# A change to a kernel

A Trainium2 kernel in raw Bass. Each change is traced through the code before it is run; then its result is given, and at the end why.

## The inputs

The reference program's inputs, by name, type and shape:

~~~text
L0_attn_x: float32 [4, 512, 512]
L0_attn_qkv: float32 [512, 1536]
L0_attn_o_proj: float32 [512, 512]
L0_attn_gamma: float32 [512]
L0_attn_beta: float32 [512]
L0_ffn_W1: float32 [2048, 512]
L0_ffn_W2: float32 [512, 2048]
L0_ffn_W3: float32 [2048, 512]
L1_attn_B: float32 [256, 512]
L1_attn_C: float32 [512, 256]
L1_attn_D: float32 [512]
L1_ffn_gate_w: float32 [1408, 512]
L1_ffn_up_w: float32 [1408, 512]
L1_ffn_down_w: float32 [512, 1408]
L1_ffn_gate_s: float32 [1408]
L1_ffn_up_s: float32 [1408]
L1_ffn_down_s: float32 [512]
~~~

## The kernel

This version passes the check below. Parts that the changes do not touch are left out, as marked.

~~~python
from contextlib import ExitStack
import numpy as np
import concourse.bass as bass
import concourse.mybir as mybir
from concourse.alu_op_type import AluOpType as ALU
F32 = mybir.dt.float32
F32R = mybir.dt.float32r
I32 = mybir.dt.int32
MAX = bass.bass_isa.ReduceOp.max
ACT = mybir.ActivationFunctionType
AX = mybir.AxisListType
P = 128
D = 512
# ... lines 14 to 16 left out
TT = TOK // P
PT = 2 * TT
# ... lines 19 to 25 left out
UNITS = {"A": HA // P, "B": HB // P}
# ... lines 27 to 32 left out
PASSES = [("A", 0, 0), ("A", 0, 1), ("A", 2, 0), ("A", 2, 1), ("B", 3, 0), ("B", 3, 1), ("B", 5, 0), ("B", 5, 1)]
BEFORE_T, BEFORE_B, BEFORE_S = 2, 4, 6
W_OF = {"p1": 1, "p5": 3, "p6": 4, "p2": 2, "p7": 5, "p3": 6, "p4": 0}
FIRST_W, LATER_W, LAST_W = slice(2 * 128, 10 * 128), slice(10 * 128, 14 * 128), slice(0, 2 * 128)
# ... lines 37 to 39 left out
FW_PARTS = [(0, slice(i, i + 1)) for i in range(4)] + [(1, slice(0, 2)), (1, slice(2, 4)), (2, slice(0, 4)), (3, slice(0, 4))]
# ... lines 41 to 45 left out
LATE = {4: {}, 5: {0: (5, 6, 7)}, 6: {0: (1, 2), 1: (3,)}, 7: {0: (5, 6, 7)}}
FINISH = {4: {}, 5: {1: (0, 1), 2: (2, 3), 3: (4,), 4: (5, 6, 7)}, 6: {}, 7: {1: (0, 1), 2: (2, 3), 3: (4, 5, 6, 7)}}
STATS = {4: {0: (0, 1), 1: (2, 3), 2: (4, 5), 3: (6, 7)}, 5: {3: (0, 1, 2, 3), 4: (4, 5), 5: (None, None, 6, 7)},
         6: {2: (0, 1), 3: (2, 3, 4, 5), 4: (6, 7)}, 7: {}}
FIRST_SUMS, LAST_SUMS = {8: 0, 9: 2}, {8: 1, 9: 3}
FINISHED_BY_POOL = (0, 2, 4, 6)
NORMS = {4: (3, 4, 5, 6), 5: (4, 5, 6, 7), 6: (4, 4, 5, 6), 7: ()}
# ... lines 53 to 58 stand in the diff
TURNS = {4: (4, 5, 6, 7), 5: (5, 6, 7, 8), 6: (4, 5, 6, 7), 7: ()}
AHEAD = (0, 1, 2)
class Pass:
    def __init__(self, no, kind, li, pair, u0, v0, w2_0):
        self.no, self.kind, self.li, self.pair = no, kind, li, pair
        self.u0, self.v0, self.n, self.w2_0 = u0, v0, UNITS[kind], w2_0
# ... lines 65 to 67 left out
        self.norms = NORMS.get(no, tuple(range(self.offset + 3, self.offset + 3 + PT // 2)))
        self.turn_slots = TURNS.get(no, tuple(range(self.offset + 4, self.offset + 4 + PT // 2)))
        self.downs = [[] for _ in range(self.n + 1)]
        self.turns = [[] for _ in range(self.n + 1)]
class Plan:
    def __init__(self):
        self.passes, self.bank, self.free_by, self.user = [], {}, {}, {}
        self.lo_no, self.hid_set, self.w2_slot_free, self.before = {}, {}, {}, {}
        self.u = self.w2 = self.d = self.lo = self.uses = 0
        self.own, self.other, self.spare = [], [], 2
        self.turn = self.norm = PT
        self.norm_base = {}
        for no in range(len(PASSES)):
            if no == BEFORE_T:
                self.norm += PT
                self.downs_before_t = self.d
                self.user = {}
            if no == BEFORE_S:
# ... lines 86 to 88 left out
        self.bank[key] = b = RING + 3 - banks + self.uses % banks
# ... lines 90 to 92 left out
    def add_pass(self, no):
        kind, li, pair = PASSES[no]
        ps = Pass(no, kind, li, pair, self.u, self.u + (no >= BEFORE_S), self.w2)
        self.passes.append(ps)
        if no not in (BEFORE_T - 1, len(PASSES) - 1):
            self.norm_base[no] = self.norm
            self.norm += PT
        tiles = {s: [] for s in range(ps.n + 1)}
        split, newest = len(ps.groups) - 2 if kind == "B" else -1, {}
        for g, blocks in enumerate(ps.groups):
            for i in range(PT):
                if g != split or i < TT:
                    tiles[min(ps.n, blocks[-1] + 1 + i // TT)].append((g, i))
        for s in range(ps.n + 1):
            for g, i in tiles[s]:
                self.before[self.d] = newest.get(i)
                newest[i] = self.d
                if s == ps.n and kind == "B" and i < len(END_BANKS):
                    self.bank["d", self.d] = END_BANKS[i]
                    self.user[END_BANKS[i]] = ("d", self.d)
                    ps.downs[s].append((g, i, self.d))
                    self.d += 1
                else:
                    self.down(ps.downs[s], g, i, 3)
                if i == PT - 1:
                    for b in ps.groups[g]:
                        self.w2_slot_free[self.w2 + b + 4] = self.d - 1
# ... lines 120 to 127 left out
        if kind == "B":
            for b in ps.groups[split]:
                self.w2_slot_free[self.w2 + b + 4] = self.d - 1
# ... lines 131 to 162 left out
        for what, c, tiles in STATE_ORDER:
# ... lines 164 to 180 left out
def build(nc, t):
    plan = Plan()
    passes = plan.passes
# ... lines 184 to 192 left out
    with ExitStack() as ctx:
        def sem(name):
            return ctx.enter_context(nc.semaphore(name))
# ... lines 196 to 210 left out
        w2 = at("w2", [P, 4, 2, D], F32R, "w2")
# ... lines 212 to 220 left out
        half_down_s = at("half_down_s", [P, D], F32, "hds")
# ... lines 222 to 289 left out
        ps_ = ctx.enter_context(nc.psum_tensor("psum", [P, 8, D], F32))
        def bank(b):
            return ps_[:, b, :]
# ... lines 293 to 311 left out
        out_done = sem("out_done")
# ... lines 313 to 329 left out
        down_ready, added, x_final = sem("down_ready"), sem("added"), sem("x_final")
# ... lines 331 to 346 left out
        score_ready, max_ready, exp_ready, p_full, p_ready = (sem("score_ready"), sem("max_ready"), sem("exp_ready"),
                                                              sem("p_full"), sem("p_ready"))
        att_done, att_added = sem("att_done"), sem("att_added")
        dve_step, pool_step, table_in = sem("dve_step"), sem("pool_step"), sem("table_in")
        freed = {"d": added, "n": turned, "s": s_ready}
# ... lines 352 to 357 stand in the diff
                t_use[key] = len(t_use)
        filled = {key: n + 1 for n, key in enumerate(t_use)}
        def nth(n, slots):
# ... lines 361 to 367 stand in the diff
            return passes[ps.no + 1] if ps.no + 1 < len(passes) and ps.no + 1 not in (BEFORE_T, BEFORE_S) else None
        def conv_base(no):
            return 7 * no + (4 if no >= BEFORE_S else 0)
        def converted(no, m):
            return conv_base(no) + CONVERSIONS[no].index(m) + 1
        def all_turned(no):
            if no - 1 in SWAPPED:
                return turn_in, PT // 2 * LANDED * (SWAPPED.index(no - 1) + 1)
            if no == BEFORE_T:
                return s_in, 2 * LANDED
            return turned, TT * {0: 2, BEFORE_S - 1: 3, BEFORE_S: 7, BEFORE_S + 1: 8}[no]
# ... lines 379 to 384 left out
        def turns_before(ps):
            return PT // 2 * LANDED * SWAPPED.index(ps.no)
        def swaps_before(ps):
            return PT * SWAPPED.index(ps.no)
        def paired(no):
            return no - 1 in SWAPPED + HALF_SWAPPED or no == BEFORE_T
        def of_unit(u):
            return next(ps.no for ps in passes if ps.u0 <= u < ps.u0 + ps.n)
# ... lines 393 to 399 left out
        def seeds_before(ps):
            return PT * (ps.no - BEFORE_B)
        def ended_before(ps, i):
            return passes[ps.no - 1].downs[-1][i][2] + 1
        def after_ternary(ps, s):
            return s == 0 and ps.no > BEFORE_B and ps.no != BEFORE_S
# ... lines 406 to 434 left out
        def fw_parts(s):
            return [(n, rows) for n, (quarter, rows) in enumerate(FW_PARTS) if quarter == s]
        def norm_event(ps):
            return CH * {0: 0, 2: 2, 3: 3, 4: 3, 5: 4, 6: 5}[ps.no] + 2 * (1 - ps.pair)
# ... lines 439 to 448 left out
        def s_blocks(c):
            return slice(2 * (c % 3), 2 * (c % 3) + 2)
# ... lines 451 to 474 left out
        def three(pe, out, a_hi, a_lo, b_hi, b_lo, start, stop, zero=None, onto=False):
            pe.matmul(out, a_hi, b_hi, start=start, stop=False, skip_group_check=onto)
            if zero != "b":
                last = pe.matmul(out, a_hi, b_lo, start=False, stop=stop and zero == "a", skip_group_check=onto)
            if zero != "a":
                last = pe.matmul(out, a_lo, b_hi, start=False, stop=stop, skip_group_check=onto)
            return last
# ... lines 482 to 486 left out
        def _(sp):
            def w13_part(v, block, cols, landed):
                sp.dma_start(w13[:, v % 2, 0, cols].bitcast(F32), w13_kept[block][:, cols]).then_inc(landed[v % 2], 16)
# ... lines 490 to 497 left out
            def half_load(ps, c):
                sp.wait_ge(half_stored, half_stores_before(ps) + LANDED * (c + 1))
                if c == 0:
                    sp.wait_ge(c22_read, ps.u0 + 3)
                else:
                    sp.wait_ge(down_ready, ps.downs[4][-1][2] + 1)
                for b in range(P // BLOCK):
                    sp.dma_start(xs[b * BLOCK:(b + 1) * BLOCK, 2 * c:2 * c + 2, :, 0:2 * P].rearrange("p h k t -> p (h k) t"),
# ... lines 506 to 512 stand in the diff
                        half_store(ps, c)
            def w13_load(v, block, second_before=None, with_low=True, low_before=False, halves=None):
                if v < 2 * UNITS["A"]:
                    sp.wait_ge(kept13[block % 2], nth(block, 2))
# ... lines 517 to 530 left out
                if second_before is None:
                    w13_part(v, block, slice(0, FIRST_W.stop), w13_in)
# ... lines 533 to 543 left out
            def w2_load(n, block):
                if 0 <= n - passes[BEFORE_T].w2_0 < 4:
                    sp.wait_ge(att_done, CH * TT)
                else:
                    sp.wait_ge(down_ready, plan.w2_slot_free[n] + 1)
# ... lines 549 to 553 left out
                sp.dma_start(w2[:, n % 4, :, :].rearrange("p a n -> p (a n)").bitcast(F32),
                             w2_kept[block]).then_inc(w2_in[n % 4], 16)
            def flat_load(n):
                first, second = ((t["w1a"][n], t["w3a"][n]) if n < W13_BASE["B"] else (t["b"][0], t["b"][1])
                                 if n == W13_BASE["S"] else (t["gate"][n - W13_BASE["B"]], t["up"][n - W13_BASE["B"]]))
                landed, _ = raw_landed(n)
# ... lines 560 to 577 left out
            def w2_out(n):
# ... lines 579 to 581 left out
                source = w2[:, n % 4, :, :] if n < W2_BASE["B"] else (prep2_last if n == LAST_W2 else prep2)[:, :, :]
                sp.dma_start(w2_kept[n], source.rearrange("p a n -> p (a n)").bitcast(F32)).then_inc(kept2[n % 4], 16)
            def rows_in(n):
                quarter, rows = FW_PARTS[n]
                for at in (rows,) if rows.stop - rows.start < 4 else (slice(0, 2), slice(2, 4)):
# ... lines 587 to 601 left out
            def mix_raw_load(r):
                sp.wait_ge(mix_stored[r // 2], 16)
                if r < 2:
                    sp.wait_ge(turn_ready, PT)
# ... lines 606 to 621 left out
            def turn_load(ps, k):
                c, cols = k // 2, slice(k % 2 * 2 * P, (k % 2 + 1) * 2 * P)
# ... lines 624 to 706 left out
            for s in range(1, UNITS["A"]):
# ... lines 708 to 714 left out
                if s in passes[0].norms:
                    turn_load(passes[0], passes[0].norms.index(s))
# ... lines 717 to 719 left out
            for ps in passes[1:]:
# ... lines 721 to 736 left out
                            xt_load(h + i)
                    for c in range(2):
                        s_turn(c)
                for s in range(ps.n):
# ... lines 741 to 747 stand in the diff
                        if ps.no + 1 < len(passes):
                            following = passes[ps.no + 1]
                            if following.no == BEFORE_S:
                                w13_load(S_UNIT, W13_BASE["S"])
# ... lines 752 to 756 left out
                    if early and not late_low:
                        w13_low_load(ps.v0 + s + 1, W13_BASE[ps.kind] + s + 1)
                    if ps.no in SWAPPED and s in ps.norms:
                        turn_load(ps, ps.norms.index(s))
                    if ps.no == 1:
                        if s == 0:
                            sp.dma_start(half_down_s[:, :], t["down_s"]).then_inc(hds_in, 16)
                        if 1 <= s <= UNITS["B"] + 1:
                            w13_out(W13_BASE["B"] + s - 1)
                            w2_out(W2_BASE["B"] + s - 1)
                            if s == UNITS["B"] + 1:
                                w2_out(LAST_W2)
                        elif s in TWICE_IN and s + 1 < ps.n:
                            if s == TWICE_IN[1]:
# ... lines 771 to 777 stand in the diff
                sp.wait_ge(x_final, 2 * PT + (c + 1) * TT)
                sp.dma_start(t["out"][:, c * TT:(c + 1) * TT, :], x[:, c * TT:(c + 1) * TT, :]).then_inc(out_done, 16)
            for i in range(PT):
                by_pool = sum(k <= i for k in FINISHED_BY_POOL)
                if i in FINISHED_BY_POOL:
# ... lines 783 to 790 stand in the diff
                base = BX if s < 3 else BV
                pe.wait_ge(fw_ready if low else fw_hi_ready, n + 1)
                for i in range(rows.start, rows.stop):
                    for j in range(4):
                        if s and i == 0 and not low:
# ... lines 796 to 812 left out
            def mix(m, js):
                a, b = 2 * m, 2 * m + 1
                for j in js:
                    pe.wait_ge(att_lo_done, 2 * KD + 2 if m else 2 * j + 2)
                    for k in range(KD):
                        if m and j == 0:
                            pe.wait_ge(mix_copied, k + 1)
                        last = three(pe, bank(BV + k), att_hi[a][:, j, k * P:(k + 1) * P],
# ... lines 821 to 824 left out
            def turn(source, b):
                for k in range(KD):
                    last = pe.transpose(ps_[:, b, k * P:(k + 1) * P], source[:, k * P:(k + 1) * P], ident[:, :])
# ... lines 828 to 832 left out
            def product(ps, s, name, b, start, exact, done):
# ... lines 834 to 836 left out
                for k in range(2):
                    ws = slice((2 * w + k) * P, (2 * w + k + 1) * P)
                    last = three(pe, bank(b), w13[:, v % 2, 0, ws], w13[:, v % 2, 1, ws], xc_hi[:, X_OF[name], k, :],
# ... lines 840 to 854 left out
            def first_product(ps, s, exact):
                u = ps.u0 + s
# ... lines 857 to 859 left out
                if ps.no == BEFORE_S and s == 0:
                    pe.wait_ge(tanh_ready, 2 * CH)
                if after_ternary(ps, s):
                    pe.wait_ge(added, ended_before(ps, END_BANKS.index(BX)))
# ... lines 864 to 868 left out
            def fifth_product(ps, s, exact):
                u = ps.u0 + s
# ... lines 871 to 877 left out
                if ps.no == BEFORE_S and s == 0:
                    user, n = plan.state_user[BV]
                    pe.wait_ge(freed[user], n + 1)
                if after_ternary(ps, s):
                    pe.wait_ge(added, ended_before(ps, END_BANKS.index(BV)))
                product(ps, s, "p5", BV, True, exact, p5_done)
            def first_half(ps, s, exact):
# ... lines 885 to 888 left out
                pe.wait_ge(y_seeded, ps.u0 + s + 1)
                product(ps, s, "p6", BY, False, exact, p6_done)
                product(ps, s, "p2", BX, False, exact, p2_done)
                if ps.kind == "B" and s in AHEAD:
                    fifth_product(ps, s + 1, exact)
            def second_half(ps, s, exact):
# ... lines 895 to 901 stand in the diff
                ahead = ps.kind == "B" and s in AHEAD
                if ahead:
                    first_product(ps, s + 1, exact)
                product(ps, s, "p3", BZ, False, exact, p3_done)
                if ps.kind == "B" and s + 1 < ps.n and not ahead:
# ... lines 907 to 919 stand in the diff
                for b in ps.groups[g]:
                    n = ps.w2_0 + b
                    if ps.no == 0:
                        pe.wait_ge(w2_ready, n + 1)
                    else:
                        pe.wait_ge(w2_in[n % 4], nth(n - BLOCKS["A"], 4))
            def down(ps, g, i, d, exact):
                onto = ps.kind == "B" and g == len(ps.groups) - 1
                if onto:
                    pe.wait_ge(seeded, seeds_before(ps) + SEED_ORDER.index(i) + 1)
                else:
# ... lines 931 to 937 stand in the diff
                for i in tiles:
                    pe.wait_ge(seeded, seeds_before(ps) + SEED_ORDER.index(i) + 1)
                    last = group(ps, g, i, plan.bank["d", ps.downs[-1][i][2]], False, False, exact,
                                 i == FILL_ORDER[0])
                if tiles[-1] == FILL_ORDER[-1]:
# ... lines 943 to 948 left out
            def run(ps, exact=False):
                for s in range(ps.n):
# ... lines 951 to 960 left out
                    for g, i, d in ps.downs[s]:
# ... lines 962 to 967 left out
                for g, i, d in ps.downs[ps.n]:
                    down(ps, g, i, d, exact)
            def state_up(c, j):
                b, v, m = 2 * (c % 2) + j, S_UNIT, s_blocks(c).start
                if c < 2:
                    pe.wait_ge(xc_ready, conv_base(BEFORE_S) - 4 + 2 * c + 2)
                    if j == 0:
# ... lines 975 to 979 left out
                        pe.wait_ge(added, ended_before(passes[BEFORE_S], END_BANKS.index(BZ if c else BY)))
# ... lines 981 to 987 left out
                for h in range(2):
                    for k in range(2):
                        w = 2 * (1 - j) + h
                        ws = slice((2 * w + k) * P, (2 * w + k + 1) * P)
                        last = three(pe, bank(b), w13[:, v % 2, 0, ws], w13[:, v % 2, 1, ws], xc_hi[:, m + h, k, :],
# ... lines 993 to 997 left out
            def state_down(c, i, d):
                ts = slice(i * P, (i + 1) * P)
# ... lines 1000 to 1004 left out
                for j in range(2):
                    n, h = S_W2 + j, 2 * (c % 2) + j
                    last = three(pe, bank(plan.bank["d", d]), hid[:, h, 0, ts], hid[:, h, 1, ts], w2[:, n % 4, 0, :],
                                 w2[:, n % 4, 1, :], j == 0, j == 1)
                last.then_inc(down_ready, 1)
            def state_space():
                pe.wait_ge(p5_kept, S_UNIT)
                n = plan.s_turn
                for what, c, tiles in STATE_ORDER:
# ... lines 1014 to 1073 left out
            def attention():
# ... lines 1075 to 1084 left out
                for c in range(CH):
                    v_pair(c, 0)
                    pe.wait_ge(t_free, t_use["q", c, 1] + 1)
                    if c == 0:
                        pe.wait_ge(p5_kept, T_UNITS)
                        pe.wait_ge(added, T_DOWNS)
# ... lines 1091 to 1151 left out
        def _(act):
# ... lines 1153 to 1188 left out
            def convert(ps, m):
# ... lines 1190 to 1208 left out
                else:
                    act.wait_ge(freeing[m], ps.v0 if m == 6 else ps.u0)
                copy(xc_hi[:, m, :, :], sources[m], AF.Copy).then_inc(xc_hi_ready, 1)
            def state_convert(m):
                act.wait_ge(turned, all_turned(BEFORE_S)[1] - PT)
# ... lines 1214 to 1231 left out
            def w2_split(n):
                act.wait_ge(w2raw_in[n % 2], nth(n, 2))
                if n < BLOCKS["A"]:
                    if n == 0:
                        act.wait_ge(fw_full, 16)
                    if n >= 4:
                        act.wait_ge(down_ready, plan.w2_slot_free[n] + 1)
# ... lines 1239 to 1358 left out
            def silu_c12(ps, s):
# ... lines 1360 to 1363 left out
                if u == S_UNIT:
                    act.wait_ge(skip_done, 2 * PT)
                copy(other(u), bank(BZ), AF.Silu, scale=gate_scale(ps, s)).then_inc(c12_read, 1)
            def up_slot(ps, s):
# ... lines 1368 to 1423 left out
                if last:
# ... lines 1425 to 1430 left out
                    act.wait_ge(down_ready, ps.downs[s][-1][2] + 1)
                if u != 1:
                    hid_high(u, 1)
            def seed(ps, i):
                _, _, d = ps.downs[-1][i]
# ... lines 1436 to 1438 left out
                else:
                    reader = {BX: c11_read, BV: p5_kept, BZ: c12_read, BY: c22_ready, BW: c21_read}[plan.bank["d", d]]
                    act.wait_ge(reader, ps.u0 + ps.n)
                act.wait_ge(added, plan.before[d] + 1)
# ... lines 1443 to 1448 left out
            def ternary_slot(ps, s):
                u, last, ahead = ps.u0 + s, s == ps.n - 1, s in AHEAD
                if after_ternary(ps, s):
                    act.wait_ge(added, ended_before(ps, END_BANKS.index(BY)))
# ... lines 1453 to 1478 left out
                if after_ternary(ps, s):
                    act.wait_ge(added, ended_before(ps, END_BANKS.index(BW)))
# ... lines 1481 to 1487 left out
            def ternary_end(ps):
# ... lines 1489 to 1495 left out
                act.wait_ge(fill_done, ps.no - BEFORE_B + 1)
# ... lines 1497 to 1506 left out
            def tanh(c, blocks=(0, 1)):
                for j in blocks:
# ... lines 1509 to 1515 left out
                    if c >= 2 and j == 0:
                        act.wait_ge(down_ready, plan.s_downs[c - 2][TT - 1][2] + 1)
                    copy(hid[:, 2 * (c % 2) + j, 0, :], sg[:, j, :], AF.Copy).then_inc(hid_hi_ready, 1)
            def state_norm(c):
                for i in range(TT):
                    if c >= 2:
                        if c == 2:
                            act.wait_ge(skip_done, TT + i + 1)
                        else:
                            act.wait_ge(x_final, 2 * PT)
                        normalise(CH * 4 + c, i, s_tile(c, i)).then_inc(sn_ready, 1)
                    else:
                        act.wait_ge(skip_done, PT + i + 1)
# ... lines 1529 to 1539 left out
            def state_space():
# ... lines 1541 to 1551 left out
                act.wait_ge(xc_ready, conv_base(BEFORE_S))
# ... lines 1553 to 1573 left out
            def p_hi(c, i):
# ... lines 1575 to 1578 left out
                copy(hid[:, p_at(c, i), 0, 0:n], ps_[:, 4 + i, 0:n], AF.Copy).then_inc(att_hi_ready, 1)
            def s_norm(c):
                for i in range(TT):
                    if c == 0:
                        act.wait_ge(y_added, 2 * PT)
                        act.wait_ge(stats2_ready, PT)
                        act.wait_ge(*stored(PT - 2))
                        act.wait_ge(*stored(PT - 1))
# ... lines 1587 to 1696 left out
        def _(pool):
# ... lines 1698 to 1710 left out
            def chunk():
# ... lines 1712 to 1719 left out
                pool.tensor_tensor(shift[:, tokens], neg_mean[:, :], rstd[:, tokens], ALU.mult).then_inc(rstd_ready, 1)
            def second(h):
# ... lines 1722 to 1730 left out
                pool.tensor_tensor(shift2[:, out], minus_mean2, rstd2[:, out], ALU.mult).then_inc(rstd2_ready, 1)
                pool.wait_ge(fn_ready, 2 * h + 2)
                for j in range(2):
                    i = 2 * h + j
                    pool.tensor_tensor(x[:, i, :], x[:, i, :], first_norm_tile(h, j), ALU.add).then_inc(y_added, 1)
# ... lines 1736 to 1739 left out
            def skip(tile, out, term):
                step(pool.tensor_tensor(term, tile, skip_row[:, :], ALU.mult))
                pool.tensor_tensor(out, out, term, ALU.add).then_inc(skip_done, 1)
            def state_skip(c, i):
                n = TT * (c - 2) + i
                pool.wait_ge(sn_ready, n + 1)
                pool.wait_ge(skip_done, PT + n)
                if c == CH - 1:
                    pool.wait_ge(sturn_ready, n + 1)
                    pool.tensor_tensor(y[:, i, :], y[:, i, :], skip_row[:, :], ALU.mult).then_inc(skip_done, 1)
# ... lines 1750 to 1757 left out
            pool.tensor_scalar(half_down_s[:, :], half_down_s[:, :], 0.5, 0.0, ALU.mult, ALU.add).then_inc(half_ready, 1)
# ... lines 1759 to 1786 left out
            for k in FINISHED_BY_POOL:
                _, i, d = passes[-1].downs[-1][k]
                pool.wait_ge(added, d + 1)
                pool.tensor_tensor(x[:, PT + i, :], x[:, PT + i, :], y[:, i, :], ALU.add).then_inc(x_ended, 1)
        @block.vector
        def _(dve):
            tt = nc.vector.tensor_tensor
# ... lines 1794 to 1822 left out
            def normalise(event, tile, out):
                i = event % CH * TT + tile
                dve.wait_ge(rstd_ready, event + 1)
                nc.vector.tensor_scalar(out, x[:, i, :], rstd[:, i:i + 1], shift[:, i:i + 1], ALU.mult,
                                        ALU.add).then_inc(xn_ready, 1)
# ... lines 1828 to 1852 left out
            def att_part_low(j):
                for i in range(2):
                    dve.wait_ge(att_hi_done, 2 * j + i + 1)
                    tt(att_lo[i][:, j, :], att_raw[i][:, j, :], att_hi[i][:, j, :], ALU.subtract).then_inc(att_lo_done, 1)
            def att_low(i):
                dve.wait_ge(att_hi_done, 2 * KD + i - 1)
                tt(att_lo[i][:, :, :], att_raw[i % 2][:, :, :], att_hi[i][:, :, :], ALU.subtract).then_inc(att_lo_done, 1)
            def mix_low(r):
                dve.wait_ge(mix_hi_ready, r + 1)
                tt(mix_prep[:, 1, :, :], mix_in_raw[:, :, :], mix_prep[:, 0, :, :], ALU.subtract).then_inc(mix_ready, 1)
            def sums(ps, step):
                b11, b21, b12, b22, t2 = (xs[:, n, :, :] for n in range(5))
                if step == 0:
# ... lines 1866 to 1868 left out
                    tt(b12, b22, b12, ALU.subtract).then_inc(sums_ready, 1)
                elif step == 1:
                    dve.wait_ge(sums_ready, 4 * ps.no + 1)
                    if ps.no == BEFORE_S:
                        dve.wait_ge(skip_done, 2 * PT)
                    tt(t2, b12, b11, ALU.add).then_inc(sums_ready, 1)
                elif step == 2:
# ... lines 1876 to 1878 left out
                    tt(xn[:, 0:2, :], b22, t2, ALU.subtract).then_inc(sums_ready, 1)
                else:
                    tt(xn[:, 2:4, :], b21, t2, ALU.subtract).then_inc(sums_ready, 1)
            def convert(ps, m):
                dve.wait_ge(xc_hi_ready, converted(ps.no, m))
                tt(xc_lo[:, m, :, :], sources[m], xc_hi[:, m, :, :], ALU.subtract).then_inc(xc_ready, 1)
            def state_convert(m):
                dve.wait_ge(xc_hi_ready, conv_base(BEFORE_S) - 4 + m + 1)
                tt(xc_lo[:, m, :, :], s_sources[m], xc_hi[:, m, :, :], ALU.subtract).then_inc(xc_ready, 1)
# ... lines 1888 to 1901 left out
            def w13_sums(n):
# ... lines 1903 to 1909 left out
                tt(flat[:, 7, :], r3, flat[:, 5, :], ALU.subtract).then_inc(flat_ready, 1)
            def w13_split(n):
                dve.wait_ge(w13_hi_ready, n + 1)
                out = w13[:, n % 2, :, :] if n < UNITS["A"] else prep13
                tt(out[:, 1, :], w13_source(n), out[:, 0, :], ALU.subtract).then_inc(w13_ready, 1)
            def w2_split(n):
# ... lines 1916 to 1918 left out
                tt(lo, w2_in_raw[:, n % 2, :], hi, ALU.subtract).then_inc(w2_ready, 1)
            def add_tile(ps, g, i, d):
                at_x, b = x[:, PT * ps.pair + i, :], bank(plan.bank["d", d])
                dve.wait_ge(down_ready, d + 1)
                if ps.kind != "B":
                    tt(at_x, b, at_x, ALU.add).then_inc(added, 1)
                elif g == 0:
                    if ps.no > BEFORE_B:
                        dve.wait_ge(x_final, PT * (ps.no - BEFORE_B - 1) + i + 1)
                    nc.vector.tensor_copy(y[:, i, :], b).then_inc(added, 1)
                elif g < len(ps.groups) - 1:
                    dve.wait_ge(added, plan.before[d] + 1)
                    tt(y[:, i, :], b, y[:, i, :], ALU.add).then_inc(added, 1)
                else:
                    dve.wait_ge(half_ready, 1)
                    tt(y[:, i, :], b, half_down_s[:, :], ALU.mult).then_inc(added, 1)
            def finish_tile(ps, i, d):
                at_x = x[:, PT * ps.pair + i, :]
                dve.wait_ge(added, d + 1)
                tt(at_x, at_x, y[:, i, :], ALU.add).then_inc(x_final, 1)
# ... lines 1939 to 1947 left out
            def seed_z(u):
# ... lines 1949 to 1954 left out
                tt(bank(BZ), bank(BY), own(u), ALU.add).then_inc(z_seeded, 1)
            def sum_c22(u):
                dve.wait_ge(w_seeded, u + 1)
                tt(own(u), bank(BY), own(u), ALU.add).then_inc(c22_ready, 1)
            def up_scale(ps, s):
                return up_s[:, s:s + 1] if ps.kind == "B" else 1.0
            def gated_second(ps, s):
# ... lines 1962 to 1964 left out
                nc.vector.scalar_tensor_tensor(own(u), own(u), scale, other(u), ALU.mult,
                                               ALU.mult).then_inc(c22_read, 1)
            def gated_first(ps, s):
# ... lines 1968 to 1970 left out
                nc.vector.scalar_tensor_tensor(sg[:, 0, :], bank(BW), scale, sg[:, 0, :], ALU.mult,
                                               ALU.mult).then_inc(c21_read, 1)
# ... lines 1973 to 1997 left out
            def xt_low(h):
                dve.wait_ge(xt_hi_ready, h + 1)
                dve.wait_ge(affine_ready, h + 1)
                tt(xt_cols(xt_lo, h), raw_cols(h), xt_cols(xt_hi, h), ALU.subtract).then_inc(xt_ready, 2)
            def up_slot(ps, s):
                u, following, last = ps.u0 + s, follower(ps), s == ps.n - 1
                early, preparing = ps.no == BEFORE_T - 1, ps.no == 1 and 1 <= s <= UNITS["B"] + 1
# ... lines 2005 to 2089 left out
            def tail(ps):
                following, m = follower(ps), 4
                tiles = ps.downs[ps.n]
# ... lines 2093 to 2099 left out
                dve.wait_ge(added, tiles[-1][2] + 1)
            def extra(ps, s, n):
                late, final, tiles = (table[ps.no].get(s, ()) for table in (LATE, FINISH, STATS))
# ... lines 2103 to 2111 left out
                if n < len(final):
                    finish_tile(passes[ps.no - 1], *passes[ps.no - 1].downs[-1][final[n]][1:])
                    return
                n -= len(final)
                if n < len(tiles) and tiles[n] is not None:
                    if ps.no == BEFORE_S - 1:
                        dve.wait_ge(x_final, tiles[n] + 1)
                    if ps.no == BEFORE_S:
                        dve.wait_ge(added, plan.s_downs[2 + tiles[n] // TT][tiles[n] % TT][2] + 1)
                    norm_stat(tiles[n] % TT)
            def convert_next(ps, m):
                if follower(ps):
                    convert(follower(ps), m)
                elif ps.no == BEFORE_S - 1 and m < 4:
                    state_convert(m)
            def ahead_slot(ps, s):
                u = ps.u0 + s
# ... lines 2129 to 2135 left out
                else:
                    if ps.no > BEFORE_B:
# ... lines 2138 to 2148 left out
            def ternary_slot(ps, s):
                u, last = ps.u0 + s, s == ps.n - 1
                if after_ternary(ps, s):
                    dve.wait_ge(added, ended_before(ps, END_BANKS.index(BZ)))
# ... lines 2153 to 2157 left out
                behind = bool(ps.downs[s]) and s not in ps.open
                if behind:
                    add_tile(ps, *ps.downs[s][0])
# ... lines 2161 to 2166 left out
                for k, (g, i, d) in enumerate(ps.downs[s]):
                    if k or not behind:
                        add_tile(ps, g, i, d)
                    extra(ps, s, k + 1)
                for c in range(2):
                    if ps.no in HALF_SWAPPED and s == ps.norms[2 * c]:
# ... lines 2173 to 2183 left out
                else:
                    hid_low(u, 0)
                    hid_low(u, 1)
            def ternary_end(ps):
                tiles, m = ps.downs[-1], 2
# ... lines 2189 to 2195 stand in the diff
                    if ps.no == BEFORE_S - 1:
                        if k == 1:
                            convert_next(ps, 2)
                        if k == TT - 1:
                            finish(ps, 0)
                            convert_next(ps, 3)
                            state_stats(2)
                    if ps.no == len(passes) - 1 and k and k - 1 not in FINISHED_BY_POOL:
                        finish_tile(ps, *tiles[k - 1][1:])
# ... lines 2205 to 2211 stand in the diff
                n = TT * (c - 2) + i
                dve.wait_ge(s_hi_ready, n + 1)
                cols = slice(i * P, (i + 1) * P)
                tt(xc_lo[:, s_blocks(c), :, cols], bank_tiles(plan.bank["s", n]), xc_hi[:, s_blocks(c), :, cols],
                   ALU.subtract).then_inc(s_ready, 1)
            def state_add(c, i):
                _, tile, d = plan.s_downs[c][i]
# ... lines 2219 to 2222 left out
                dve.wait_ge(down_ready, d + 1)
                tt(x[:, tile, :], bank(plan.bank["d", d]), x[:, tile, :], ALU.add).then_inc(added, 1)
            def state_term(i):
                tile = TT * (CH - 1) + i
                dve.wait_ge(skip_done, tile + 1)
                tt(x[:, tile, :], x[:, tile, :], y[:, i, :], ALU.add).then_inc(term_added, 1)
            def state_stats(c, tiles=range(TT)):
                if c >= 2:
                    dve.wait_ge(x_final, PT + TT * (c - 1))
                else:
                    dve.wait_ge(added, plan.s_downs[c][TT - 1][2] + 1)
                norm_stats(tiles)
            def state_space():
                following = passes[BEFORE_S]
                finish(passes[BEFORE_S - 1], 1)
# ... lines 2238 to 2283 left out
            def pair_lo(key, dst_hi, dst_lo):
                w = t_use[key]
                for i in range(2):
                    lows[0] += 1
                    dve.wait_ge(att_hi_ready, lows[0])
                    last = tt(dst_lo[:, 2 * key[2] + i, :], bank(w % 2 * 2 + i), dst_hi[:, 2 * key[2] + i, :], ALU.subtract)
                last.then_inc(t_free, 1)
            lows = [0]
            def maxima(c, i):
# ... lines 2293 to 2296 left out
                nc.vector.tensor_scalar(negmax[:, i:i + 1], rowmax[:, i:i + 1], -SCORE_SCALE, None,
                                        ALU.mult).then_inc(max_ready, 1)
            def p_lo(c, i):
# ... lines 2300 to 2303 left out
                tt(hid[:, h, 1, 0:n], ps_[:, 4 + i, 0:n], hid[:, h, 0, 0:n], ALU.subtract).then_inc(p_ready, 1)
            def attended(c, i):
                link(nc.vector.reciprocal(rowinv[:, i:i + 1], rowsum[:, i:i + 1]))
                at_x = x[:, c * TT + i, :]
                dve.wait_ge(att_done, TT * c + i + 1)
                dve.wait_ge(y_added, TT * c + i + 1)
                nc.vector.scalar_tensor_tensor(at_x, bank(4 + i), rowinv[:, i:i + 1], at_x, ALU.mult,
                                               ALU.add).then_inc(att_added, 1)
            def s_turn(c):
                if c == 0:
                    dve.wait_ge(xt_swapped, 2 * PT)
                else:
                    dve.wait_ge(s_stored, 32)
                for i in range(TT):
                    dve.wait_ge(xn_ready, 2 * PT + TT * c + i + 1)
# ... lines 2319 to 2473 left out
~~~

## The check

Each version is built for the chip and then run in the instruction-level simulator with its race detector on. The run must end, and the outputs must be finite and agree with the reference within bounds. A version can fail by a data race, a semaphore race, a deadlock, NaN or inf, wrong values, a read of memory that it has not written, or a refusal by the build. The simulator fills memory that was never written with NaN and refuses most reads of bytes that still belong to an earlier tile.

## Change 1, to the kernel above

~~~diff
--- before.py
+++ after.py
@@ -53,6 +53,8 @@
 CONVERSIONS = {no: (3, 0, 2, 1, 4, 5, 6) if no == BEFORE_S else tuple(range(7)) for no in range(len(PASSES))}
 SWAPPED = (0, 2, 3)
 HALF_SWAPPED = (BEFORE_B, BEFORE_S)
+BEHIND_TERNARY = (BEFORE_B + 1, BEFORE_S + 1)
+COLUMN_HALVES = (slice(0, D // 2), slice(D // 2, D))
 BLOCK = 32
 LANDED = 16 * 4
 FIRST_CONVERSION = {5: 6, 6: 5, 7: 6}
@@ -352,6 +354,7 @@
         T_UNITS = passes[BEFORE_T].u0
         T_DOWNS = plan.downs_before_t
         S_UNIT, S_W2 = plan.s_unit, plan.s_w2
+        LAST_DOWN = passes[-1].downs[-1][-1][2]
         t_use = {("q", 0, 0): 0, ("q", 0, 1): 1}
         for c in range(CH):
             for key in [("v", c, 0), ("v", c, 1)] + [("q", c + 1, j) for j in range(2) if c + 1 < CH]:
@@ -361,7 +364,7 @@
             return 16 * (n // slots + 1)
         last_nth, landed = {}, [0, 0]
         for ps in passes[BEFORE_B:]:
-            for s in range(2, ps.n):
+            for s in range(1 if ps.no in BEHIND_TERNARY else 2, ps.n):
                 landed[(ps.v0 + s) % 2] += 1
                 last_nth[ps.no, s] = landed[(ps.v0 + s) % 2]
         def follower(ps):
@@ -506,7 +509,7 @@
                                  half_scratch[c][:, b, :, :, :].rearrange("i k a t -> i k (a t)")).then_inc(half_in, 16)
             def halves_between(ps, s):
                 for c in range(2):
-                    if s - 2 == ps.norms[2 * c]:
+                    if s - (2 if ps.no == BEFORE_B else 3) == ps.norms[2 * c]:
                         half_load(ps, c)
                 for c in range(2):
                     if s - 1 == ps.norms[2 * c]:
@@ -741,7 +744,7 @@
                     early, late_low = ps.kind == "B" and s < 4, ps.kind == "B" and s in AHEAD
                     if s + 1 < ps.n:
                         w13_load(ps.v0 + s + 1, W13_BASE[ps.kind] + s + 1,
-                                 ps.u0 + s - 1 if ps.kind == "B" and s else None, not early,
+                                 ps.u0 + s - 1 if ps.kind == "B" and (s or ps.no in BEHIND_TERNARY) else None, not early,
                                  ps.kind == "B" and s - 1 in AHEAD, (ps, s) if ps.no in HALF_SWAPPED else None)
                     else:
                         w2_load(ps.w2_0 + s, W2_BASE[ps.kind] + s)
@@ -771,7 +774,7 @@
                                 xt_store(0)
                             xt_load(TWICE_IN.index(s) - 1)
                             xt_store(TWICE_IN.index(s))
-                    if ps.no == BEFORE_S - 1 and s == 1:
+                    if ps.no == BEFORE_S - 1 and s == 3:
                         sp.wait_ge(xc_ready, conv_base(ps.no) + 7)
                         sp.dma_start(skip_row[:, :], t["skip_d"]).then_inc(skip_in, 16)
             for c in range(2):
@@ -783,8 +786,12 @@
                     sp.wait_ge(x_ended, by_pool)
                 else:
                     sp.wait_ge(x_final, 3 * PT + i + 1 - by_pool)
-                sp.dma_start(t["out"][:, PT + i, :], x[:, PT + i, :]).then_inc(out_done, 16)
-            sp.wait_ge(out_done, 16 * (2 + PT))
+                if i < PT - 1:
+                    sp.dma_start(t["out"][:, PT + i, :], x[:, PT + i, :]).then_inc(out_done, 16)
+            for half, cols in enumerate(COLUMN_HALVES):
+                sp.wait_ge(x_final, 3 * PT + PT - len(FINISHED_BY_POOL) + half)
+                sp.dma_start(t["out"][:, 2 * PT - 1, cols], x[:, 2 * PT - 1, cols]).then_inc(out_done, 16)
+            sp.wait_ge(out_done, 16 * (3 + PT))
         @block.tensor
         def _(pe):
             def fw_rows(s, n, rows, low):
@@ -895,7 +902,7 @@
                 u = ps.u0 + s
                 if ps.kind == "B":
                     rest_wait(ps, s)
-                    if s > 1:
+                    if s > 1 or s and ps.no in BEHIND_TERNARY:
                         pe.wait_ge(w13_last_in[(ps.v0 + s) % 2], 16 * last_nth[ps.no, s])
                 pe.wait_ge(z_seeded, u + 1)
                 product(ps, s, "p7", BY, False, exact, p7_done)
@@ -907,13 +914,13 @@
                     first_product(ps, s + 1, exact)
                 pe.wait_ge(w_seeded, u + 1)
                 product(ps, s, "p4", BW, False, exact, p4_done)
-            def group(ps, g, i, b, start, stop, exact, waits=False):
+            def group(ps, g, i, b, start, stop, exact, waits=False, cols=slice(0, D)):
                 blocks, c, ts = ps.groups[g], i // TT, slice(i % TT * P, (i % TT + 1) * P)
                 for j, block in enumerate(blocks):
                     if waits:
                         pe.wait_ge(hid_ready, plan.lo_no[ps.u0 + block, c])
                     n, h = ps.w2_0 + block, hid_of(ps.u0 + block, c)
-                    last = three(pe, bank(b), h[:, 0, ts], h[:, 1, ts], w2[:, n % 4, 0, :], w2[:, n % 4, 1, :],
+                    last = three(pe, ps_[:, b, cols], h[:, 0, ts], h[:, 1, ts], w2[:, n % 4, 0, cols], w2[:, n % 4, 1, cols],
                                  start and j == 0, stop and j == len(blocks) - 1, "b" if exact else None, not start)
                 return last
             def group_wait(ps, g):
@@ -931,7 +938,8 @@
                     bank_free("d", d)
                 if i % TT == 0:
                     group_wait(ps, g)
-                group(ps, g, i, plan.bank["d", d], not onto, True, exact, i % TT == 0).then_inc(down_ready, 1)
+                for cols in COLUMN_HALVES if d == LAST_DOWN else (slice(0, D),):
+                    group(ps, g, i, plan.bank["d", d], not onto, True, exact, i % TT == 0, cols).then_inc(down_ready, 1)
             def fill(ps, tiles, exact):
                 g = len(ps.groups) - 2
                 group_wait(ps, g)
@@ -2189,7 +2197,8 @@
                 for k, tile in enumerate(tiles):
                     if follower(ps) and k == len(END_BANKS):
                         break
-                    add_tile(ps, *tile)
+                    if tile[2] < LAST_DOWN:
+                        add_tile(ps, *tile)
                     if follower(ps) and k in (1, 3, 4):
                         convert_next(ps, m)
                         m += 1
@@ -2205,7 +2214,13 @@
                 if follower(ps):
                     convert_next(ps, 5)
                 if ps.no == len(passes) - 1:
-                    finish_tile(ps, *tiles[-1][1:])
+                    _, i, d = tiles[-1]
+                    for half, cols in enumerate(COLUMN_HALVES):
+                        dve.wait_ge(down_ready, d + half + 1)
+                        tt(y[:, i, cols], ps_[:, plan.bank["d", d], cols], half_down_s[:, cols], ALU.mult).then_inc(added, 1)
+                        dve.wait_ge(added, d + half + 1)
+                        at_x = x[:, PT * ps.pair + i, cols]
+                        tt(at_x, at_x, y[:, i, cols], ALU.add).then_inc(x_final, 1)
             def state_low(c, j):
                 low(("s", c, j), hid[:, 2 * (c % 2) + j, :, :], sg[:, j, :], BEFORE_S)
             def state_x_low(c, i):
~~~

### Trace

1. Inventory, in the diff's order.
- `BEHIND_TERNARY` = (5, 7), and `COLUMN_HALVES` = columns 0:256 and 256:512.
- `LAST_DOWN` is the number of the last down tile of pass 7.
- `last_nth` counts from s = 1 in passes 5 and 7, on `w13_last_in`.
- `halves_between` delays the half loads of pass 6 by one slot (`xs`, `half_in`).
- `w13_load` gets a `second_before` at s = 0 of passes 5 and 7.
- The `skip_row` load moves from s = 1 to s = 3 of pass 5.
- The last output tile is stored in two halves; `out_done` now totals 3 + PT.
- `second_half` waits on `w13_last_in` at s = 1 in passes 5 and 7.
- `group` takes `cols`; `down` runs twice for `LAST_DOWN`, with two `down_ready` increments.
- `ternary_end` skips `add_tile` for the last tile and does multiply and add by halves (`y`, `x`, `added`, `x_final`).

2. `last_nth`. For pass 5 the loop is now `range(1, ps.n)`, so block v0+1 gets a number in its parity's count, before v0+3. The load for s+1 = 1 is issued at s = 0, where `(s or ps.no in BEHIND_TERNARY)` makes `second_before` = ps.u0 - 1. The load, the count and the PE wait `s > 1 or s and ps.no in BEHIND_TERNARY` all begin at block 1. Passes 4 and 6 still begin at 2 in all three places, since s = 0 gives None there. Block 0 of a pass is never counted or waited for.

3. Is the split-off part read before its wait? `LAST_W` is columns 0:256, which is w = 0, and `W_OF` gives w = 0 to p4 alone. p1 uses w = 1, inside `FIRST_W`. p4 of block 1 stands in `second_half`, behind the wait. The reads of the high weights are covered. The body for a non-None `second_before` is left out (in 517-530 and 533-543), but it already serves s = 1 onward. Its argument names unit u0 - 1, which is the previous user of slot (v0+1) % 2, as u0+s-1 is for any s. Nothing circular appears, because unit u0 - 1 belongs to the pass before.

4. Half loads. In pass 6, `norms` is (4, 4, 5, 6). The stores fall at s - 1 = 4 and 5, thus s = 5 and 6. The loads now fall at s - 3 = 4 and 5, thus s = 7 and 8. `FIRST_SUMS` starts the sums at slot 8. Can SP at s = 8 be blocked by the DVE sums of slot 8? `half_load` waits for `half_stored`, for `c22_read` at u0+3 or for the downs of slot 4, all older than slot 8. The load of block 9 reuses the slot of block 7, also older. Slot 9 exists in `FIRST_SUMS`, so s = 8 satisfies `s + 1 < ps.n`. The later load still precedes its consumer through `half_in`; no cycle shows in the printed lines.

5. `skip_row`. The DMA waits for `xc_ready` at conv_base(5) + 7, as before, and only stands two slots later. Its readers wait on `skip_in` in left-out lines. Moving it later cannot expose a write over an earlier reader.

6. Output counts. PT = 8, with pool tiles 0, 2, 4, 6. `x_final` stands at 24 before pass 7's finishes. DVE finishes tiles 1, 3 and 5 at k = 2, 4, 6, giving 27. The two halves give 28 and 29. SP at i = 7 waits 24 + 8 - 4 = 28, and the halves wait 28 and 29. These match. `out_done`: 2 + 7 + 2 = 11 stores, and the wait is 16 * 11. The stores read disjoint column halves of tile 15, each after its own finish.

7. `added` and `down_ready`. Before the last tile, `added` is d = `LAST_DOWN`. Half 0 waits `down_ready` >= d + 1, multiplies, makes `added` d + 1 and waits for it. Half 1 uses d + 2 in both. PE increments `down_ready` once per half, so the counts reach d + 1 and d + 2. Pool's wait for tile 6 is `added` >= d, met. `half_ready` is no longer waited for in the last tile, but tile k = 0 of the same last group already made DVE wait for it through `add_tile`.

8. Accumulation by halves. For the last tile `onto` is true, so start is False in every matmul, and `seeded` was waited for. No matmul clears the bits, so half 1 cannot disturb half 0's sums. Shapes: output [128, 256], moving operand w2 [128, 256], stationary [128, 128]; legal. The `waits` argument is False since 7 % 4 = 3; `group_wait` is likewise skipped, as tile 4 did it.

9. PSUM bank use during those halves. The writes are `three(pe, ps_[:, b, cols], ...)` with b = `plan.bank["d", LAST_DOWN]`, the same b for both trips of `for cols in COLUMN_HALVES`. 256 fp32 columns are 1 KiB, so both halves lie in one 2 KiB bank and span all 128 partitions, hence all four quadrants. Does anything hold PE's second trip until DVE has read the first half? In `down` the `seeded` wait stands before the loop, and `group_wait` is skipped. Inside the loop `group` has no wait. PE issues half 1's matmuls directly after half 0's last one.

10. Does anything hold the DVE read until half 1 is complete? The read is `tt(y[:, i, cols], ps_[:, plan.bank["d", d], cols], half_down_s[:, cols], ALU.mult)` behind `dve.wait_ge(down_ready, d + half + 1)`. For half 0 this is d + 1, met by the first half's completion. At that moment PE has three matmuls per block of the last group left to write into columns 256:512 of the same bank. So a VectorE read and TensorE writes touch one bank and the same quadrants, unordered.

11. The columns are disjoint; does that save it? The Trainium skill's PSUM page says that two engines in one bank and quadrant collide even at different addresses, raise an error and can return wrong read data. Its rule is to guard by bank, not by address. In the old form one `down_ready` increment followed all matmuls of the bank, so the read was ordered. DVE could be late on a given run, through its work on the previous tiles, but no semaphore makes it so; the two accesses have no ordering path.

12. Weighing. The split loads, the delayed half loads and all the counts close. The half-bank hand-over in the last down tile does not: PE's second half against DVE's first-half read. The values themselves would be right in a model without collisions, and nothing waits for ever. The forecast is a PSUM bank conflict at the very end of the run. The remaining doubt is whether the detector judges by bank or only by bytes.

Verdict before the run: it fails with a data race (chance of passing: 14 in 100).

### Result

The version failed with a data race.

~~~text
PsumBankConflict: PSUM bank conflict (core 0): DVE READ(psum) and the earlier PE WRITE(psum) both use PSUM bank 5, partitions 0-31, and nothing orders them: the earlier instruction is PE instruction #7487 and engine DVE is only synchronized with PE instructions through #7483.
Prior Instruction I-11276 :  PE Matmult out=[dt.float32@psum_set+2816:[[4096, 128], [1, 256]]] in=[dt.float32r@w2_54_set+1280:[[4096, 128], [1, 256]], dt.float32r@hid_55_set+3968:[[5120, 128], [1, 128]]] start_tensor_calc=False stop_tensor_calc=True tile_size=(128, 128) tile_position=(0, 0)  update:S[down_ready]++1
Current Instruction I-23563 : DVE TensorTensor wait:S[down_ready]>=416 out=[dt.float32@y_63_set+3584:[[4096, 128], [1, 256]]] in=[dt.float32@psum_set+2560:[[4096, 128], [1, 256]], dt.float32@half_down_s_65_set:[[512, 128], [1, 256]]] op=AluOpType.mult  update:S[added]++1
~~~

## Trying a fix

Steps 9 to 11 found it: PE #7487 writes from column 256 of bank 5 (2816), DVE reads from column 0 (2560) after `down_ready` >= 416, thus d = 415. Both DVE halves must wait for 417, the count after PE's second trip; vector and store halves stay.

~~~diff
--- before.py
+++ after.py
@@ -2217,5 +2217,5 @@
                     _, i, d = tiles[-1]
                     for half, cols in enumerate(COLUMN_HALVES):
-                        dve.wait_ge(down_ready, d + half + 1)
+                        dve.wait_ge(down_ready, d + len(COLUMN_HALVES))
                         tt(y[:, i, cols], ps_[:, plan.bank["d", d], cols], half_down_s[:, cols], ALU.mult).then_inc(added, 1)
                         dve.wait_ge(added, d + half + 1)
~~~

PE raises `down_ready` to 417 only with the last matmul into bank 5, so neither DVE half can meet a PE write there. PE waits for nothing from these halves, so no cycle arises, and `added`, `x_final` and `out_done` keep their counts. The message came at the end of the run, which leaves little room for a hidden fault; the half stores and the final values are still unchecked. Chance of passing: 90 in 100.

The patched version passed the check.

The patched version passes the check; it was not run on a chip. The patch cures the fault: 417 counts PE's last matmul into the bank. It gives up the overlap of PE's second trip with DVE's first half, while the halved multiply, add and store stay. No printed wait now stops at 416, so PE's two trips are kept without a printed use. The run tested every hunk together, so none is proven alone.

## Why change 1 failed

The rule that decides the case is on the Trainium skill's PSUM page, and the message applies it: guard by bank and quadrant, not by address. Before the change, a single `down_ready` increment after the whole `group(...)` gave `add_tile` that guard.

A chip would be harmed too where the accesses overlap: the page measures `PSUM_COLLISION` for a TensorE write against a VectorE read, at disjoint columns too, with wrong read data.

The trace in hindsight. The forecast before the first run was right, and its deciding steps 9 to 11 hold. The recounts agree: `x_final` waits 28 and 29, `out_done` 2 + 7 + 2 = 11 stores, half loads at slots 7 and 8. The count in step 10, three matmuls per block, does not fit the message well: from #7483 to #7487 there are four PE instructions, which is not a multiple of three. Two per block over two blocks would fit, which is what `three` issues when `exact` is set; the calls of `run` are left out, so this is likely and not shown. The conflict does not depend on that count. The result settles the doubt in step 12: the checker judges by bank, since the two reported spans of 256 columns do not meet. Step 3 rested partly on the left-out body of `w13_load`, step 4 on left-out `half_in` waits, and step 5 on left-out `skip_in` readers; the patched version keeps those edits and passes the check with them.

To carry over. When a PSUM result is split into column pieces so that another engine can start early, check whether the pieces share a bank and quadrant; if they do, the reader's wait must cover the matmuls of all those pieces into that bank and quadrant, or the later ones must wait for the read.
